# A change to a kernel

A Trainium2 kernel in raw Bass. Each change is traced through the code before it is run; then its result is given, and at the end why.

## The inputs

From the reference program:

~~~python
kernel_name = 'mk_lm_tower_d2_tok_ids1024_r4_09b19f'
~~~

The reference program's inputs, by name, type and shape:

~~~text
x: int32 [2, 1024]
L0_tok_W0: float32 [8000, 512]
L0_tok_W1: float32 [512, 256]
L0_attn_w_qkv: float32 [768, 256]
L0_attn_w_proj: float32 [256, 256]
L0_attn_b_proj: float32 [256]
L0_ffn_router_w: float32 [8, 256]
L0_ffn_router_b: float32 [8]
L0_ffn_gate_up_w: float32 [8, 512, 256]
L0_ffn_gate_up_b: float32 [8, 512]
L0_ffn_down_w: float32 [8, 256, 256]
L0_ffn_down_b: float32 [8, 256]
L1_attn_Wq: float32 [256, 256]
L1_attn_Wk: float32 [256, 256]
L1_attn_Wv: float32 [256, 256]
L1_attn_Wo: float32 [256, 256]
L1_ffn_w1: float32 [1024, 256]
L1_ffn_b1: float32 [1024]
L1_ffn_w2: float32 [256, 1024]
L1_ffn_b2: float32 [256]
~~~

## The kernel

This version passes the check below. Parts that the changes do not touch are left out, as marked.

~~~python
from contextlib import ExitStack
import concourse.bass as bass
from concourse import mybir
F32 = mybir.dt.float32
F32R = mybir.dt.float32r
BF16 = mybir.dt.bfloat16
I32 = mybir.dt.int32
U32 = mybir.dt.uint32
ALU = mybir.AluOpType
ACT = mybir.ActivationFunctionType
AX = mybir.AxisListType
P = 128
# ... lines 13 to 15 left out
def lm_tower(nc, ids, W0, w1_tok, wqkv0, wproj0, bproj0, router_w, router_b, expert_w, gate_up_b,
             down_b, wqkv1, wproj1, w1, b1, w2, b2, out):
    NT = ids.shape[1]
    VOCAB, KD = W0.shape
    D = out.shape[1]
    B = 2
    TB = NT // B
    T = TB * P
    KT = KD // P
    KC = D // P
    H, HD = 16, 16
    G = H // 4
    NG = B * G
    NE = router_w.shape[2]
# ... lines 30 to 42 left out
    scratch = nc.dram_tensor("qk_parts", (2, 2, 3, B * D, T), BF16, kind="Internal").ap()
    with ExitStack() as ctx:
        semaphores = []
        def sem(name):
            semaphores.append(ctx.enter_context(nc.semaphore(name)))
            return semaphores[-1]
        waited = sem("waited")
        def plain(eng):
            eng.sem_inc(waited, 1)
        def sb(name, shape, dt=F32, scope=ctx):
            return scope.enter_context(nc.sbuf_tensor(name, shape, dt))
        ps = ctx.enter_context(nc.psum_tensor("ps", [P, 8, 512], F32))
        h = sb("h", [P, NT, D])
        w1t_sb = sb("w1t_sb", [P, KT, D])
        wqkv_sb = [sb(f"wqkv_sb{n}", [P, KC, 3 * D]) for n in range(2)]
        wproj_sb = [sb(f"wproj_sb{n}", [P, KC, D]) for n in range(2)]
        bproj_sb = sb("bproj_sb", [P, D])
        rw_sb = sb("rw_sb", [P, KC, NE])
        rb_sb = sb("rb_sb", [P, NE])
        gub_sb = sb("gub_sb", [P, NE, 4])
        sgb_sb = sb("sgb_sb", [P, NE, 4])
        upb_sb = sb("upb_sb", [P, NE, 4])
        dnb_sb = sb("dnb_sb", [NE, D])
        w1T = [sb(f"w1T{n}", [P, KC, HC * P], F32R) for n in range(2)]
        w2T = [sb(f"w2T{n}", [P, HC, D], F32R) for n in range(2)]
        b1_sb = sb("b1_sb", [P, HC])
        b2_sb = sb("b2_sb", [P, D])
        ids_sb = sb("ids_sb", [P, NT], I32)
        ident = sb("ident", [P, P])
        identb = sb("identb", [P, P], BF16)
        mask_qk = sb("mask_qk", [P, P], BF16)
# ... lines 74 to 80 stand in the diff
        w_in = {n: sem(f"w_in_{n}") for n in ("tok", "qkv0", "mlp", "rest", "ids")}
        const_made = sem("const_made")
        id_step, ids_ready = sem("id_step"), sem("ids_ready")
        gathered = [ctx.enter_context(nc.semaphore(f"gathered{t}")) for t in range(TB)]
        rows_T, rows_Tc = sem("rows_T"), sem("rows_Tc")
        emb_done, h_ready = sem("emb_done"), sem("h_ready")
        alpha_step, sign_done, eff_done, wT_ps, wT_hi, wT_lo = (
            sem(n) for n in ("alpha_step", "sign_done", "eff_done", "wT_ps", "wT_hi", "wT_lo"))
        W_BLOCKS = [("w1", c, k) for k in range(KC) for c in range(HC)] + \
                   [("w2", k, c) for c in range(HC) for k in range(KC)]
        def embed_phase():
            with ExitStack() as scope:
                rows = sb("rows", [P, TB, KD], scope=scope)
                rowsT = sb("rowsT", [P, 2, KD], scope=scope)
                raw_w1 = sb("raw_w1", [P, HC, D], scope=scope)
                raw_w2 = sb("raw_w2", [P, KC, HC * P], scope=scope)
                sgn_w1 = sb("sgn_w1", [P, HC, D], scope=scope)
                sgn_w2 = sb("sgn_w2", [P, KC, HC * P], scope=scope)
                alpha = sb("alpha", [P, HC + KC], scope=scope)
                idf = sb("idf", [P, NT], scope=scope)
                idn = sb("idn", [P, NT], scope=scope)
                idc = sb("idc", [P, NT], U32, scope=scope)
                tok_scale = sb("tok_scale", [P, NT], scope=scope)
                block = scope.enter_context(nc.Block())
                @block.sync
                def _(sp):
                    sp.dma_start(ids_sb[:], ids).then_inc(w_in["ids"], 16)
# ... lines 108 to 111 left out
                    for dst, src in ((wqkv_sb[1], wqkv1), (wproj_sb[0], wproj0), (wproj_sb[1], wproj1),
                                     (rw_sb, router_w), (gub_sb, gate_up_b), (dnb_sb, down_b),
# ... lines 114 to 118 left out
                def _(pool):
                    for m in (ident, identb, mask_qk, mask_kq):
                        nc.gpsimd.memset(m[:], 0.0).then_inc(const_made, 1)
                    pool.wait_ge(const_made, 1 + 4)
                    for m in (ident, identb):
# ... lines 124 to 129 left out
                    nc.gpsimd.iota(expert_no[:], pattern=[[1, NE]], base=0, channel_multiplier=0,
                                   allow_small_or_imprecise_dtypes=True).then_inc(const_made, 1)
                    pool.wait_ge(ids_ready, 1 + 1)
                    for b in range(B):
# ... lines 134 to 144 left out
                def _(dve):
# ... lines 146 to 151 left out
                    nc.vector.tensor_scalar(tok_scale[:], idf[:], 0.0, float(D) ** 0.5, ALU.not_equal,
                                            ALU.mult).then_inc(id_step, 1)
                    dve.wait_ge(id_step, 1 + 3)
                    nc.vector.tensor_tensor(idn[:], idn[:], idf[:], ALU.add).then_inc(id_step, 1)
# ... lines 156 to 159 left out
                    nc.vector.tensor_reduce(alpha[:, 0:HC], raw_w1[:], AX.X, ALU.add,
                                            apply_absolute_value=True).then_inc(alpha_step, 1)
                    nc.vector.tensor_reduce(alpha[:, HC:HC + KC], raw_w2[:], AX.X, ALU.add,
                                            apply_absolute_value=True).then_inc(alpha_step, 1)
                    dve.wait_ge(alpha_step, 1 + 2)
                    nc.vector.tensor_scalar(alpha[:, 0:HC], alpha[:, 0:HC], 1.0 / D, None,
# ... lines 166 to 178 left out
                    for n, (sg, w, al) in enumerate(parts):
                        dve.wait_ge(sign_done, 1 + 2 + (1 if n < HC else 2))
                        nc.vector.scalar_tensor_tensor(sg, sg, al, w, ALU.mult, ALU.add).then_inc(eff_done, 1)
# ... lines 182 to 190 left out
                    nc.vector.tensor_scalar(upb_sb[:], gub_sb[:], 1.0, None, ALU.add)
                @block.tensor
                def _(pe):
                    pe.wait_ge(const_made, 1 + 9)
                    pe.wait_ge(w_in["tok"], 1 + 16)
                    with pe.Fori(0, B) as b:
                        for t in range(TB + 1):
                            if t < TB:
                                pe.wait_ge(gathered[t], 16 * (b + 1))
                                pe.wait_ge(rows_Tc, 1 + TB * b + max(t - 1, 0))
                                for k in range(KT):
                                    last = nc.tensor.transpose(ps[:, t % 2, k * P:(k + 1) * P],
                                                               rows[:, t, k * P:(k + 1) * P], ident[:])
                                last.then_inc(rows_T, 1)
                            if t >= 1:
                                pe.wait_ge(rows_Tc, 1 + TB * b + t)
                                pe.wait_ge(h_ready, 1 + TB * b + max(t - 2, 0))
                                for k in range(KT):
                                    last = nc.tensor.matmul(ps[:, 2 + (t - 1) % 2, 0:D],
                                                            rowsT[:, (t - 1) % 2, k * P:(k + 1) * P],
                                                            w1t_sb[:, k, :], start=(k == 0), stop=(k == KT - 1))
                                last.then_inc(emb_done, 1)
                    pe.wait_ge(eff_done, 1 + HC + KC + 2)
                    for n in range(len(W_BLOCKS) // 4):
                        if n >= 4:
                            pe.wait_ge(wT_lo, 1 + n - 3)
                        for i in range(4):
                            kind, r, c = W_BLOCKS[4 * n + i]
                            src = (sgn_w1 if kind == "w1" else sgn_w2)[:, r, c * P:(c + 1) * P]
                            last = nc.tensor.transpose(ps[:, 4 + n % 4, i * P:(i + 1) * P], src, ident[:])
                        last.then_inc(wT_ps, 1)
                @block.scalar
                def _(act):
                    act.wait_ge(ids_ready, 1 + 1)
                    with act.Fori(0, B) as b:
                        for t in range(TB + 1):
                            if t < TB:
                                act.wait_ge(rows_T, 1 + TB * b + t + 1)
                                act.wait_ge(emb_done, 1 + TB * b + max(t - 1, 0))
                                nc.scalar.activation(rowsT[:, t % 2, :], ps[:, t % 2, :],
                                                     ACT.Copy).then_inc(rows_Tc, 1)
                            if t >= 1:
                                act.wait_ge(emb_done, 1 + TB * b + t)
                                plain(act)
                                nc.scalar.activation(h[:, b * TB + t - 1, :], ps[:, 2 + (t - 1) % 2, 0:D], ACT.Copy,
                                                     scale=tok_scale[:, bass.ds(b * TB + t - 1, 1)]).then_inc(h_ready, 1)
                    for n in range(len(W_BLOCKS) // 4):
                        act.wait_ge(wT_ps, 1 + n + 1)
# ... lines 239 to 251 stand in the diff
            dve.wait_ge(xn_T, 1 + 4 * n)
            for t in range(TB):
                nc.vector.tensor_scalar(xn[:, t, :], h[:, b * TB + t, :], mv[:, t, 0:1], rsd[:, t:t + 1],
                                        ALU.subtract, ALU.mult).then_inc(xn_done, 1)
        def ln_deviation(act, n):
            act.wait_ge(mv_done, 1 + TB * (n + 1))
            nc.scalar.activation(sd[:], mv[:, :, 1], ACT.Sqrt, bias=eps_sb[:]).then_inc(sd_done, 1)
        def ln_scalar(act, n, dst, banks=(0, 1, 2, 3)):
            for c in range(NC_):
                for k in range(KC):
                    act.wait_ge(xn_T, 1 + 4 * n + KC * c + k + 1)
                    nc.scalar.activation(dst(k, c), ps[:, banks[KC * c + k], :], ACT.Copy).then_inc(xT_done, 1)
        def ln_low_parts(dve, n, x_hl, b, banks=(0, 1, 2, 3)):
            for c in range(NC_):
                for k in range(KC):
                    dve.wait_ge(xT_done, 1 + 4 * n + KC * c + k + 1)
                    cols = slice(b * T + c * 512, b * T + (c + 1) * 512)
                    nc.vector.tensor_tensor(x_hl[1][:, k, cols], ps[:, banks[KC * c + k], :],
                                            x_hl[0][:, k, cols].bitcast(F32), ALU.subtract).then_inc(xlo_done, 1)
        def ln_tensor(pe, n, xn, banks=(0, 1, 2, 3)):
            for c in range(NC_):
                pe.wait_ge(xn_done, 1 + TB * n + 4 * c + 4)
                for k in range(KC):
                    for i in range(4):
                        last = nc.tensor.transpose(ps[:, banks[KC * c + k], i * P:(i + 1) * P],
                                                   xn[:, 4 * c + i, k * P:(k + 1) * P], ident[:])
                    last.then_inc(xn_T, 1)
# ... lines 279 to 283 left out
        def qkv_phase(layer, v_all, stacks):
            with ExitStack() as scope:
                xn = sb(f"xn{layer}", [P, TB, D], scope=scope)
                xT = sb(f"xT{layer}", [P, B, KC, T], scope=scope)
                splits = sb(f"splits{layer}", [P, 2, 3, 512], BF16, scope=scope)
                rest = sb(f"rest{layer}", [P, 2, 512], scope=scope)
# ... lines 290 to 292 left out
                n0, m0 = B * 2 * layer, B * layer
                @block.vector
                def _(dve):
                    for b in range(B):
                        ln_vector(dve, n0 + b, b, xn)
                    with dve.Fori(0, B) as b:
# ... lines 299 to 310 left out
                def _(act):
                    def transposed(b):
                        ln_scalar(act, n0 + b, lambda k, c: xT[:, b, k, c * 512:(c + 1) * 512])
# ... lines 314 to 320 left out
                    def v_out(b):
                        for t in range(TB):
                            act.wait_ge(v_ps, 1 + TB * (m0 + b) + t + 1)
                            nc.scalar.activation(v_all[:, t, b * D:(b + 1) * D], ps[:, 6 + t % 2, 0:D],
                                                 ACT.Copy).then_inc(v_done, 1)
                    ln_deviation(act, n0)
                    transposed(0)
                    ln_deviation(act, n0 + 1)
# ... lines 329 to 334 left out
                def _(pe):
                    def qk(b):
                        m = m0 + b
                        pe.wait_ge(xT_done, 1 + 4 * (n0 + b + 1))
                        for u in range(NF):
                            qk, f, c = u // 4, u // 2 % 2, u % 2
                            pe.wait_ge(qk_r, 1 + max(NF * m + u - 1, 0))
                            for k in range(KC):
                                last = nc.tensor.matmul(ps[:, 4 + u % 2, :],
                                                        wqkv_sb[layer][:, k, qk * D + f * P:qk * D + (f + 1) * P],
# ... lines 345 to 347 left out
                    def v(b):
                        for t in range(TB):
                            pe.wait_ge(v_done, 1 + max(TB * (m0 + b) + t - 1, 0))
                            for k in range(KC):
                                last = nc.tensor.matmul(ps[:, 6 + t % 2, 0:D], xT[:, b, k, t * P:(t + 1) * P],
                                                        wqkv_sb[layer][:, k, 2 * D:3 * D],
                                                        start=(k == 0), stop=(k == KC - 1))
                            last.then_inc(v_ps, 1)
                    if layer == 0:
# ... lines 357 to 359 left out
                    ln_tensor(pe, n0, xn)
                    qk(0)
                    ln_tensor(pe, n0 + 1, xn)
# ... lines 363 to 366 left out
                def _(sp):
                    for b in range(B):
                        m = m0 + b
                        for u in range(NF):
                            qk, f, c = u // 4, u // 2 % 2, u % 2
                            sp.wait_ge(qk_lo, 1 + NF * m + u + 1)
                            dst = scratch[layer, qk, :, b * D + f * P:b * D + (f + 1) * P, c * 512:(c + 1) * 512]
# ... lines 374 to 377 left out
                        if b == 0:
                            load_stack(sp, layer, 0, 0, stacks)
                if layer == 0:
                    @block.gpsimd
                    def _(pool):
                        pool.wait_ge(w_in["rest"], 1 + 16 * 10)
                        with pool.Fori(0, B) as b:
                            pool.wait_ge(xn_done, 1 + TB * (b + 1))
                            for t in range(TB):
                                nc.gpsimd.tensor_tensor(h[:, b * TB + t, :], h[:, b * TB + t, :], bproj_sb[:],
                                                        ALU.add).then_inc(res_bias, 1)
# ... lines 389 to 392 left out
        def load_stack(sp, layer, it, i, stacks):
            for qk, parts in ((0, Q_PARTS), (1, K_PARTS)):
                for r, part in enumerate(parts):
                    src = scratch[layer, qk, part, bass.ds(it * CW, CW), :]
                    sp.dma_start(stacks[r * HD:(r + 1) * HD, i, qk, :, :],
                                 src.rearrange("(j d) t -> d j t", d=HD)).then_inc(stack_in[layer][i], 16)
        def make_vg(pool, layer, vg):
            nc.gpsimd.memset(vg[:], 0.0).then_inc(vg_made, 1)
            pool.wait_ge(vg_made, 1 + 2 * layer + 1)
            nc.gpsimd.memset(vg[:, :, :, :, HD:HD + 1], 1.0).then_inc(vg_made, 1)
            pool.wait_ge(vg_made, 1 + 2 * layer + 2)
# ... lines 404 to 446 left out
        def pe_token_major(pe, n, qc, bank, oT):
            pe.wait_ge(oT_done, 1 + QC * n + qc + 1)
            pe.wait_ge(attn_done, 1 + QC * n + qc)
            for i in range(4):
                last = nc.tensor.transpose(ps[:, bank, i * P:(i + 1) * P], oT[:, i * P:(i + 1) * P], ident[:])
            last.then_inc(o_ps, 1)
        def dve_norm(dve, layer, n, it, qc, bank, dsum, rden, attn):
            o = ps[:, bank, :].rearrange("p (i j c) -> p i j c", i=4, j=4)
            dve.wait_ge(o_ps, 1 + QC * n + qc + 1)
            nc.vector.tensor_scalar(dsum[:], o[:, :, :, HD], 1e-9 if layer == 0 else 0.0, None,
                                    ALU.add).then_inc(dsum_done, 1)
# ... lines 458 to 466 left out
        def reach(n):
            return 1 + (max(n, 0) if isinstance(n, int) else n)
        def values_used(n, u, size):
            if u >= size:
                return NS * n + UNITS[u - size][0] + 1
            return 0 if isinstance(n, int) and n == 0 else NS * (n - 1) + UNITS[u - size + NU][0] + 1
# ... lines 473 to 494 left out
        def softplus_attention(v_all, stacks, attn):
            LAG, NP = 7, 10
            TAIL = NP + 1
            with ExitStack() as scope:
# ... lines 499 to 572 left out
                def _(pool):
# ... lines 574 to 576 left out
                    def step(it, rnd, i, s):
# ... lines 578 to 581 left out
                        if s == TAIL and not (isinstance(it, int) and it >= NG - 2):
# ... lines 583 to 585 left out
        at_ps, at_done, proj_ps, proj_done = sem("at_ps"), sem("at_done"), sem("proj_ps"), sem("proj_done")
        def proj_phase(layer, attn):
            with ExitStack() as scope:
                attnT = sb(f"attnT{layer}", [P, 2, KC, 512], scope=scope)
                block = scope.enter_context(nc.Block())
                NQ = NT // 4
                @block.tensor
                def _(pe):
                    for n in range(NQ + 1):
                        if n < NQ:
                            for k in range(KC):
                                pe.wait_ge(at_done, 1 + KC * (NQ * layer + max(n - 1, 0)))
                                for i in range(4):
                                    b, t = n * 4 // TB, n * 4 % TB + i
                                    src = attn[:, t, b * D + k * P:b * D + (k + 1) * P]
                                    last = nc.tensor.transpose(ps[:, KC * (n % 2) + k, i * P:(i + 1) * P], src, ident[:])
                                last.then_inc(at_ps, 1)
                        if n >= 1:
                            pe.wait_ge(at_done, 1 + KC * (NQ * layer + n))
                            for i in range(4):
                                t = (n - 1) * 4 + i
                                pe.wait_ge(proj_done, 1 + NT * layer + max(t - 3, 0))
                                for k in range(KC):
                                    last = nc.tensor.matmul(ps[:, 4 + t % 4, 0:D],
                                                            attnT[:, (n - 1) % 2, k, i * P:(i + 1) * P],
                                                            wproj_sb[layer][:, k, :], start=(k == 0), stop=(k == KC - 1))
                                last.then_inc(proj_ps, 1)
                @block.scalar
                def _(act):
                    for n in range(NQ):
                        for k in range(KC):
                            act.wait_ge(at_ps, 1 + KC * (NQ * layer + n) + k + 1)
                            act.wait_ge(proj_ps, 1 + NT * layer + 4 * max(n - 1, 0))
                            nc.scalar.activation(attnT[:, n % 2, k, :], ps[:, KC * (n % 2) + k, :],
# ... lines 620 to 629 stand in the diff
        gu_ps, sig_done, up_done, g_done, ga_done, a_done, ah_done, al_done, dn_ps, dn_done = (
            sem(n) for n in ("gu_ps", "sig_done", "up_done", "g_done", "ga_done", "a_done", "ah_done", "al_done",
                             "dn_ps", "dn_done"))
        rT_ps, rT_done = sem("rT_ps"), sem("rT_done")
        wh_done, wl_done = sem("wh_done"), sem("wl_done")
        ew_in = [sem("ew_in0"), sem("ew_in1")]
        NCH = NT // 4
        GUC = KC * 2 * KC * P
        WC = GUC + 2 * D
        def products(dst, lhs, rhs, n_k, stop=True):
            terms = [(k, a, b) for k in range(n_k) for a, b in ((0, 0), (1, 0), (0, 1))]
            for n, (k, a, b) in enumerate(terms):
                last = nc.tensor.matmul(dst, lhs(a, k), rhs(b, k), start=(n == 0), stop=(n == len(terms) - 1))
            return last
        def over_experts(eng, hidden, down, split):
            def expert(e, rnd, par, last):
                for c in range(NCH):
                    if c < NCH - 1:
                        hidden(e, par, c + 1)
                    elif not last:
                        hidden(e + 1, 1 - par, 0)
                    if c == 1 and not last:
                        split(e + 1, rnd + par, 1 - par)
                    down(e, par, c)
            with eng.Fori(0, NE // 2 - 1) as rnd:
                for par in range(2):
                    expert(2 * rnd + par, rnd, par, False)
            expert(NE - 2, NE // 2 - 1, 0, False)
            expert(NE - 1, NE // 2 - 1, 1, True)
        def nothing(*_):
            pass
        def experts_phase():
            with ExitStack() as scope:
                xn = sb("ffn_xn", [P, TB, D], scope=scope)
                x_hl = [sb(f"ffn_x{n}", [P, KC, NT * P], F32R, scope=scope) for n in range(2)]
                rw_hl = [sb(f"rw{n}", [P, KC, NE], F32R, scope=scope) for n in range(2)]
# ... lines 666 to 672 left out
                rs = sb("rs", [P, NT, NE], scope=scope)
                top_v = sb("top_v", [P, NT, NE], scope=scope)
                top_i = sb("top_i", [P, NT, NE], U32, scope=scope)
                top_f = sb("top_f", [P, NT, NE], scope=scope)
                gap = sb("gap", [P, 4, NT], scope=scope)
                pick = sb("pick", [P, NT, NE], scope=scope)
                cw = sb("cw", [P, NT, NE], scope=scope)
                cwT = sb("cwT", [NE, NCH, 512], scope=scope)
                rT = sb("rT", [NE, NCH, 512], scope=scope)
# ... lines 682 to 685 left out
                def rows_bc(ap):
                    return ap.rearrange("p (t o) -> p t o", o=1).to_broadcast((P, NT, NE))
                @block.sync
                def _(sp):
                    for e in range(2):
                        sp.dma_start(raw[:, e, :], expert_w[e, :, :]).then_inc(ew_in[e], 16)
                    with sp.Fori(0, NE // 2 - 1) as rnd:
# ... lines 693 to 696 left out
                def _(pool):
                    def split(e, rnd, par):
                        pool.wait_ge(wh_done, 1 + e + 1)
                        nc.gpsimd.tensor_tensor(w_hl[1][:, par, :], raw[:, par, :],
                                                w_hl[0][:, par, :].bitcast(F32), ALU.subtract).then_inc(wl_done, 1)
                    def hidden(e, par, c):
                        for hc in range(2):
                            pool.wait_ge(ah_done, 1 + 2 * (NCH * e + c) + hc + 1)
                            nc.gpsimd.tensor_tensor(a_hl[1][:, c % 2, hc, :], a_sb[:, hc, :],
                                                    a_hl[0][:, c % 2, hc, :].bitcast(F32),
                                                    ALU.subtract).then_inc(al_done, 1)
                    split(0, 0, 0)
                    hidden(0, 0, 0)
                    over_experts(pool, hidden, nothing, split)
                @block.vector
                def _(dve):
                    def hidden(e, par, c):
                        for hc in range(2):
                            w = 2 * (NCH * e + c) + hc
                            dve.wait_ge(gu_ps, 1 + w + 1)
                            nc.vector.tensor_scalar(upc[:, hc, :], ps[:, 2 * hc + 1, :], upb_sb[:, e, 2 + hc:3 + hc],
                                                    -6.0, ALU.add, ALU.max).then_inc(up_done, 1)
                            dve.wait_ge(sig_done, 1 + w + 1)
                            nc.vector.tensor_scalar(gc[:, hc, :], ps[:, 2 * hc, :], gub_sb[:, e, hc:hc + 1],
                                                    -7.0, ALU.add, ALU.max).then_inc(g_done, 1)
                            dve.wait_ge(g_done, 1 + w + 1)
                            nc.vector.scalar_tensor_tensor(gc[:, hc, :], gc[:, hc, :], 7.0, sig[:, hc, :],
                                                           ALU.min, ALU.mult).then_inc(ga_done, 1)
                            dve.wait_ge(ga_done, 1 + w + 1)
                            dve.wait_ge(up_done, 1 + w + 1)
# ... lines 727 to 733 stand in the diff
                            nc.vector.scalar_tensor_tensor(h[:, tile, :], ps[:, 4 + t, 0:D],
# ... lines 735 to 743 stand in the diff
                    nc.vector.tensor_tensor(rw_hl[1][:], rw_sb[:], rw_hl[0][:].bitcast(F32),
                                            ALU.subtract).then_inc(rw_split, 1)
                    def step(ins, k):
                        ins.then_inc(r_step, 1)
                        dve.wait_ge(r_step, 1 + k)
                    dve.wait_ge(r_ps, 1 + NCH)
                    step(nc.vector.tensor_tensor(
                        rs[:], ps[:, 7, 0:NT * NE].rearrange("p (t e) -> p t e", e=NE),
                        rb_sb[:].rearrange("p (o e) -> p o e", o=1).to_broadcast((P, NT, NE)), ALU.add), 1)
                    dve.sem_inc(dn_done, 4)
                    for t in range(NT):
                        nc.vector.max(top_v[:, t, :], rs[:, t, :]).then_inc(r_step, 1)
                    dve.wait_ge(r_step, 1 + 1 + NT)
                    nc.vector.tensor_tensor(gap[:, 0, :], top_v[:, :, 1], top_v[:, :, 0],
                                            ALU.subtract).then_inc(top_done, 1)
                    for t in range(NT):
                        nc.vector.max_index(top_i[:, t, :], top_v[:, t, :], rs[:, t, :]).then_inc(r_step, 1)
                    dve.wait_ge(r_step, 1 + 1 + 2 * NT)
                    k = 1 + 2 * NT
                    step(nc.vector.tensor_copy(top_f[:], top_i[:]), k + 1)
                    dve.wait_ge(cw_exp, 1 + 1)
                    step(nc.vector.tensor_scalar(gap[:, 2, :], gap[:, 1, :], 1.0, None, ALU.add), k + 2)
                    step(nc.vector.reciprocal(gap[:, 2, :], gap[:, 2, :]), k + 3)
                    step(nc.vector.tensor_tensor(gap[:, 3, :], gap[:, 1, :], gap[:, 2, :], ALU.mult), k + 4)
                    numbers = expert_no[:].rearrange("p (o e) -> p o e", o=1).to_broadcast((P, NT, NE))
                    step(nc.vector.tensor_tensor(cw[:], numbers, rows_bc(top_f[:, :, 0]), ALU.is_equal), k + 5)
                    step(nc.vector.tensor_tensor(pick[:], numbers, rows_bc(top_f[:, :, 1]), ALU.is_equal), k + 6)
                    step(nc.vector.tensor_tensor(cw[:], cw[:], rows_bc(gap[:, 2, :]), ALU.mult), k + 7)
# ... lines 772 to 782 stand in the diff
                        act.wait_ge(ew_in[par], 1 + 16 * (rnd + 1))
                        if not isinstance(e, int) or e > 0:
                            act.wait_ge(dn_ps, 1 + 4 * NCH * (e - 1))
                        nc.scalar.activation(w_hl[0][:, par, :], raw[:, par, :], ACT.Copy).then_inc(wh_done, 1)
                    def hidden(e, par, c):
                        for hc in range(2):
                            w = 2 * (NCH * e + c) + hc
                            act.wait_ge(gu_ps, 1 + w + 1)
                            act.wait_ge(ga_done, reach(w - 1))
                            plain(act)
                            nc.scalar.activation(sig[:, hc, :], ps[:, 2 * hc, :], ACT.Sigmoid,
                                                 bias=sgb_sb[:, e, hc:hc + 1], scale=1.702).then_inc(sig_done, 1)
                            act.wait_ge(a_done, 1 + w + 1)
                            act.wait_ge(dn_ps, reach(4 * (NCH * e + c - 1)))
                            nc.scalar.activation(a_hl[0][:, c % 2, hc, :], a_sb[:, hc, :],
                                                 ACT.Copy).then_inc(ah_done, 1)
                    nc.scalar.activation(rw_hl[0][:], rw_sb[:], ACT.Copy).then_inc(rw_split, 1)
                    def transposed(b):
                        ln_scalar(act, B + b, lambda k, c: x_hl[0][:, k, b * T + c * 512:b * T + (c + 1) * 512],
                                  LN_BANKS[b])
                    ln_deviation(act, B)
                    transposed(0)
                    split(0, 0, 0)
                    ln_deviation(act, B + 1)
                    hidden(0, 0, 0)
                    transposed(1)
                    for n in range(NCH):
                        act.wait_ge(rT_ps, 1 + n + 1)
                        nc.scalar.activation(rT[:, n, :], ps[0:NE, 4 + n % 3, :], ACT.Copy).then_inc(rT_done, 1)
                    act.wait_ge(top_done, 1 + 1)
                    nc.scalar.activation(gap[:, 1, :], gap[:, 0, :], ACT.Exp).then_inc(cw_exp, 1)
                    over_experts(act, hidden, nothing, split)
                    for n in range(NCH):
                        act.wait_ge(cwT_ps, 1 + n + 1)
                        nc.scalar.activation(cwT[:, n, :], ps[0:NE, n, :], ACT.Copy).then_inc(cwT_done, 1)
                @block.tensor
                def _(pe):
                    def hidden(e, par, c):
                        if c == 0:
                            pe.wait_ge(wh_done, 1 + e + 1)
                            pe.wait_ge(wl_done, 1 + e + 1)
                        for hc in range(2):
                            pe.wait_ge(g_done, reach(2 * (NCH * e + c) + hc - 1))
                            for gu in range(2):
                                f = gu * 2 * P + hc * P
# ... lines 828 to 834 stand in the diff
                            products(ps[:, 4 + t, 0:D], lambda x, k: a_hl[x][:, c % 2, k, t * P:(t + 1) * P],
                                     lambda x, k: dnw[x][:, par, k, :], 2).then_inc(dn_ps, 1)
                    ln_tensor(pe, B, xn, LN_BANKS[0])
                    pe.wait_ge(xlo_done, 1 + 4)
                    hidden(0, 0, 0)
                    ln_tensor(pe, B + 1, xn, LN_BANKS[1])
                    pe.wait_ge(xlo_done, 1 + 8)
                    pe.wait_ge(rw_split, 1 + 2)
                    for n in range(NCH + 1):
                        if n < NCH:
                            pe.wait_ge(rT_done, 1 + max(n - 2, 0))
                            products(ps[0:NE, 4 + n % 3, :], lambda x, k: rw_hl[x][:, k, :],
                                     lambda x, k: x_hl[x][:, k, n * 512:(n + 1) * 512], KC).then_inc(rT_ps, 1)
                        if n >= 1:
                            pe.wait_ge(rT_done, 1 + n)
                            for t in range(4 * n - 4, 4 * n):
                                last = nc.tensor.transpose(ps[:, 7, t * NE:(t + 1) * NE],
# ... lines 852 to 871 stand in the diff
        M_END = 14
        def maxes_after(u):
            return range(NM * min(u, M_END) // M_END, NM * min(u + 1, M_END) // M_END)
        am_ps, am_done, am_all, mT_ps, m_step, m_out = (
            sem(n) for n in ("am_ps", "am_done", "am_all", "mT_ps", "m_step", "m_out"))
        sb_ps, p_done, ones_done = sem("sb_ps"), sem("p_done"), sem("ones_done")
        def softmax_attention(v_all, stacks, attn):
            LAG, NP = 8, 10
            MAX_BANKS = (4, 5, 7)
            TAIL = NP + 1
            with ExitStack() as scope:
                probs = sb("probs", [P, NP, 2, 512], scope=scope)
                vg = sb("vg1", [P, 3, TB, 4, 32], scope=scope)
                oT = sb("oT1", [P, 512], scope=scope)
                dsum = sb("dsum1", [P, 4, 4], scope=scope)
                rden = sb("rden1", [P, 4, 4], scope=scope)
                mx1 = sb("mx1", [P, 4, TB], scope=scope)
                mx2 = sb("mx2", [P, 4, TB], scope=scope)
                m_rest = sb("m_rest", [4 * TB, P], scope=scope)
                m_parts = sb("m_parts", [4 * TB, 3, P], BF16, scope=scope)
                block = scope.enter_context(nc.Block())
                def last(it):
                    return isinstance(it, int) and it == NG - 1
                @block.sync
                def _(sp):
                    def send_maxima(n, i):
                        sp.wait_ge(m_step, 1 + 4 * (n + 1))
# ... lines 899 to 911 left out
                def _(pe):
                    def maxes(n, i, units):
                        for w in units:
                            j, t, k0, keys = MAXES[w]
                            diag = k0 + keys == (t + 1) * P
                            if w == 0 and not (isinstance(n, int) and n == 0):
# ... lines 918 to 926 left out
                    def max_rows(n):
                        pe.wait_ge(am_all, 1 + n + 1)
                        nc.tensor.transpose(ps[0:4 * TB, MAX_BANKS[0], 0:P], mx1[:].rearrange("p j t -> p (j t)"),
                                            ident[:]).then_inc(mT_ps, 1)
# ... lines 931 to 1013 left out
                    make_vg(pool, 1, vg)
                    for it in range(NG):
                        pool.wait_ge(pv_done, 1 + NS * (NG + max(it - 2, 0)))
                        copy_values(it, it % 3, vg, v_all)
        hid_ps, hid_f, hid_hi, hid_lo, mo_ps, mo_done, b2_done, stored = (
            sem(n) for n in ("hid_ps", "hid_f", "hid_hi", "hid_lo", "mo_ps", "mo_done", "b2_done", "stored"))
        HB_ = (0, 1, 4, 5)
        def mlp_phase():
            with ExitStack() as scope:
                xn = sb("mlp_xn", [P, TB, D], scope=scope)
                x_hl = [sb(f"mlp_x{n}", [P, KC, NT * P], F32R, scope=scope) for n in range(2)]
                hid = sb("hid", [P, 4, 512], scope=scope)
                hT = [sb(f"hT{n}", [P, 2, HC, 512], F32R, scope=scope) for n in range(2)]
                block = scope.enter_context(nc.Block())
                LN_BANKS = ((0, 1, 2, 3), (2, 3, 6, 7))
                n0 = 3 * B
                @block.vector
                def _(dve):
                    def hidden(c):
                        for f in range(HC):
                            dve.wait_ge(hid_hi, 1 + c * HC + f + 1)
                            nc.vector.tensor_tensor(hT[1][:, c % 2, f, :], hid[:, f % 4, :],
                                                    hT[0][:, c % 2, f, :].bitcast(F32), ALU.subtract).then_inc(hid_lo, 1)
                    def output(c):
                        dve.wait_ge(b2_done, 1 + NT)
                        for t in range(4):
                            w = 4 * c + t
# ... lines 1041 to 1049 stand in the diff
                        if c < NCH - 1:
                            hidden(c + 1)
                        output(c)
                @block.gpsimd
                def _(pool):
                    with pool.Fori(0, B) as b:
                        pool.wait_ge(xn_done, 1 + TB * (b + n0 + 1))
                        for t in range(TB):
                            nc.gpsimd.tensor_tensor(h[:, b * TB + t, :], h[:, b * TB + t, :], b2_sb[:],
                                                    ALU.add).then_inc(b2_done, 1)
                @block.scalar
                def _(act):
                    def hidden(c):
                        for f in range(HC):
                            w = c * HC + f
                            act.wait_ge(hid_ps, 1 + w + 1)
                            act.wait_ge(hid_lo, reach(w - 3))
                            nc.scalar.activation(hid[:, f % 4, :], ps[:, HB_[f % 4], :],
                                                 ACT.Gelu, bias=b1_sb[:, f:f + 1]).then_inc(hid_f, 1)
                            act.wait_ge(hid_f, 1 + w + 1)
                            act.wait_ge(mo_ps, reach(4 * (c - 1)))
                            nc.scalar.activation(hT[0][:, c % 2, f, :], hid[:, f % 4, :], ACT.Copy).then_inc(hid_hi, 1)
                    def transposed(b):
                        ln_scalar(act, n0 + b, lambda k, c: x_hl[0][:, k, b * T + c * 512:b * T + (c + 1) * 512],
                                  LN_BANKS[b])
                    ln_deviation(act, n0)
                    transposed(0)
                    ln_deviation(act, n0 + 1)
                    hidden(0)
                    transposed(1)
                    for c in range(1, NCH):
                        hidden(c)
                @block.tensor
                def _(pe):
# ... lines 1084 to 1088 left out
                    def output(c):
                        pe.wait_ge(hid_lo, 1 + (c + 1) * HC)
                        for t in range(4):
                            pe.wait_ge(mo_done, reach(4 * c + t - 1))
                            products(ps[:, 6 + t % 2, 0:D], lambda x, f: hT[x][:, c % 2, f, t * P:(t + 1) * P],
                                     lambda x, f: w2T[x][:, f, :], HC).then_inc(mo_ps, 1)
                    ln_tensor(pe, n0, xn, LN_BANKS[0])
                    pe.wait_ge(xlo_done, 1 + 4 * (B + 1))
                    hidden(0)
                    ln_tensor(pe, n0 + 1, xn, LN_BANKS[1])
                    for c in range(NCH):
                        if c < NCH - 1:
                            if c == 0:
                                pe.wait_ge(xlo_done, 1 + 4 * (B + 2))
# ... lines 1103 to 1105 left out
                def _(sp):
                    with sp.Fori(0, NT) as w:
                        sp.wait_ge(mo_done, 1 + w + 1)
                        sp.dma_start(out[bass.ds(w * P, P), :], h[:, w, :]).then_inc(stored, 16)
                    sp.wait_ge(stored, 1 + 16 * NT)
# ... lines 1111 to 1132 left out
        for layer in range(2):
            with ExitStack() as scope:
                v_all = attn = sb(f"v_attn{layer}", [P, TB, B * D], scope=scope)
                stacks = sb(f"stacks{layer}", [P, 3, 2, 4, T], BF16, scope=scope)
                qkv_phase(layer, v_all, stacks)
                if layer == 0:
# ... lines 1139 to 1141 left out
                proj_phase(layer, attn)
            if layer == 0:
# ... lines 1144 to 1146 left out
def kernel(**inputs):
# ... lines 1148 to 1151 left out
    D = 256
# ... lines 1153 to 1159 left out
    dn = a["L0_ffn_down_w"].transpose(0, 2, 1).reshape(8, 2, P, D).transpose(0, 2, 1, 3).reshape(8, P, 512)
# ... lines 1161 to 1185 left out
    out = nc.dram_tensor("out", (tokens, D), F32, kind="ExternalOutput").ap()
    lm_tower(nc, *args, out)
    r = run_bass_kernel_spmd(nc, [{f"in_{k}": v for k, v in arrays.items()}], core_ids=[0])
    return r.results[0]["out"].reshape(*a["x"].shape, D)
~~~

## The check

Each version is built for the chip and then run in the instruction-level simulator with its race detector on. The run must end, and the outputs must be finite and agree with the reference within bounds. A version can fail by a data race, a semaphore race, a deadlock, NaN or inf, wrong values, a read of memory that it has not written, or a refusal by the build. The simulator fills memory that was never written with NaN and refuses most reads of bytes that still belong to an earlier tile.

## Change 1, to the kernel above

~~~diff
--- before.py
+++ after.py
@@ -74,7 +74,7 @@
         mask_kq = sb("mask_kq", [P, P], BF16)
         expert_no = sb("expert_no", [P, NE])
         eps_sb = sb("eps_sb", [P, 1])
-        stats = sb("stats", [P, TB, 6])
+        stats = sb("stats", [P, NT, 6])
         mv = sb("mv", [P, TB, 2])
         sd = sb("sd", [P, TB])
         rsd = sb("rsd", [P, TB])
@@ -239,13 +239,13 @@
                         nc.scalar.activation(w_dst(0, n), ps[:, 4 + n % 4, :], ACT.Copy).then_inc(wT_hi, 1)
         st_done, mv_done, sd_done, rsd_done, xn_done, xn_T, xT_done, xlo_done = (
             sem(n) for n in ("st_done", "mv_done", "sd_done", "rsd_done", "xn_done", "xn_T", "xT_done", "xlo_done"))
-        def ln_vector(dve, n, b, xn):
+        def ln_vector(dve, n, b, xn, known=False):
             for t in range(TB):
-                nc.vector.bn_stats(stats[:, t, :], h[:, b * TB + t, :]).then_inc(st_done, 1)
+                if not known:
+                    nc.vector.bn_stats(stats[:, b * TB + t, :], h[:, b * TB + t, :]).then_inc(st_done, 1)
             for t in range(TB):
                 dve.wait_ge(st_done, 1 + TB * n + t + 1)
-                plain(dve)
-                nc.vector.bn_aggr(mv[:, t, :], stats[:, t, :]).then_inc(mv_done, 1)
+                nc.vector.bn_aggr(mv[:, t, :], stats[:, b * TB + t, :]).then_inc(mv_done, 1)
             dve.wait_ge(sd_done, 1 + n + 1)
             nc.vector.reciprocal(rsd[:], sd[:]).then_inc(rsd_done, 1)
             dve.wait_ge(rsd_done, 1 + n + 1)
@@ -620,10 +620,14 @@
                                                  ACT.Copy).then_inc(at_done, 1)
                 @block.vector
                 def _(dve):
-                    for t in range(NT):
-                        dve.wait_ge(proj_ps, 1 + NT * layer + t + 1)
-                        nc.vector.tensor_tensor(h[:, t, :], h[:, t, :], ps[:, 4 + t % 4, 0:D],
-                                                ALU.add).then_inc(proj_done, 1)
+                    for t in range(NT + 1):
+                        if t < NT:
+                            dve.wait_ge(proj_ps, 1 + NT * layer + t + 1)
+                            nc.vector.tensor_tensor(h[:, t, :], h[:, t, :], ps[:, 4 + t % 4, 0:D],
+                                                    ALU.add).then_inc(proj_done, 1)
+                        if t >= 1:
+                            dve.wait_ge(proj_done, 1 + NT * layer + t)
+                            nc.vector.bn_stats(stats[:, t - 1, :], h[:, t - 1, :]).then_inc(st_done, 1)
         rw_split, r_ps, r_step, top_done, cw_exp, cw_done, cwT_ps, cwT_done, db_ps, db_done = (
             sem(n) for n in ("rw_split", "r_ps", "r_step", "top_done", "cw_exp", "cw_done", "cwT_ps", "cwT_done",
                              "db_ps", "db_done"))
@@ -727,7 +731,15 @@
                             dve.wait_ge(al_done, reach(w - 1))
                             nc.vector.scalar_tensor_tensor(a_sb[:, hc, :], upc[:, hc, :], 8.0, gc[:, hc, :],
                                                            ALU.min, ALU.mult).then_inc(a_done, 1)
+                    def biases():
+                        for w in range(NT // 2):
+                            dve.wait_ge(db_ps, 1 + w + 1)
+                            nc.vector.tensor_tensor(h[:, 2 * w:2 * w + 2, :], h[:, 2 * w:2 * w + 2, :],
+                                                    ps[:, w % 4, :].rearrange("p (t d) -> p t d", t=2),
+                                                    ALU.add).then_inc(db_done, 1)
                     def down(e, par, c):
+                        if isinstance(e, int) and (e, c) == (NE - 1, NCH - 1):
+                            biases()
                         for t in range(4):
                             tile = 4 * c + t
                             dve.wait_ge(dn_ps, 1 + 4 * (NCH * e + c) + t + 1)
@@ -735,9 +747,9 @@
                                                            cw[:, tile, e:e + 1] if isinstance(e, int) else
                                                            cw[:, tile, bass.ds(e, 1)],
                                                            h[:, tile, :], ALU.mult, ALU.add).then_inc(dn_done, 1)
-                    ln_vector(dve, B, 0, xn)
+                    ln_vector(dve, B, 0, xn, known=True)
                     ln_low_parts(dve, B, x_hl, 0, LN_BANKS[0])
-                    ln_vector(dve, B + 1, 1, xn)
+                    ln_vector(dve, B + 1, 1, xn, known=True)
                     hidden(0, 0, 0)
                     ln_low_parts(dve, B + 1, x_hl, 1, LN_BANKS[1])
                     dve.wait_ge(rw_split, 1 + 1)
@@ -772,11 +784,6 @@
                     step(nc.vector.tensor_tensor(pick[:], pick[:], rows_bc(gap[:, 3, :]), ALU.mult), k + 8)
                     nc.vector.tensor_tensor(cw[:], cw[:], pick[:], ALU.add).then_inc(cw_done, 1)
                     over_experts(dve, hidden, down, nothing)
-                    for w in range(NT // 2):
-                        dve.wait_ge(db_ps, 1 + w + 1)
-                        nc.vector.tensor_tensor(h[:, 2 * w:2 * w + 2, :], h[:, 2 * w:2 * w + 2, :],
-                                                ps[:, w % 4, :].rearrange("p (t d) -> p t d", t=2),
-                                                ALU.add).then_inc(db_done, 1)
                 @block.scalar
                 def _(act):
                     def split(e, rnd, par):
@@ -828,7 +835,24 @@
                                 last = products(ps[:, 2 * hc + gu, :], lambda x, k: guw[x][:, par, k, f:f + P],
                                                 lambda x, k: x_hl[x][:, k, c * 512:(c + 1) * 512], KC)
                             last.then_inc(gu_ps, 1)
+                    def biases():
+                        pe.wait_ge(cw_done, 1 + 1)
+                        pe.wait_ge(g_done, 1 + 2 * NCH * NE)
+                        for n in range(NCH):
+                            for t in range(4):
+                                last = nc.tensor.transpose(ps[0:NE, n, t * P:(t + 1) * P], cw[:, 4 * n + t, :], ident[:])
+                            last.then_inc(cwT_ps, 1)
+                        for w in range(NT // 2):
+                            pe.wait_ge(cwT_done, 1 + NCH)
+                            pe.wait_ge(db_done, 1 + max(w - 3, 0))
+                            for t in range(2):
+                                last = nc.tensor.matmul(ps[:, w % 4, t * D:(t + 1) * D],
+                                                        cwT[:, w // 2, (2 * (w % 2) + t) * P:(2 * (w % 2) + t + 1) * P],
+                                                        dnb_sb[:], start=True, stop=True)
+                            last.then_inc(db_ps, 1)
                     def down(e, par, c):
+                        if isinstance(e, int) and (e, c) == (NE - 1, NCH - 1):
+                            biases()
                         pe.wait_ge(al_done, 1 + 2 * (NCH * e + c) + 2)
                         for t in range(4):
                             pe.wait_ge(dn_done, 1 + 4 * (NCH * e + c) + t + 1)
@@ -852,20 +876,6 @@
                                                            rT[:, n - 1, t % 4 * P:(t % 4 + 1) * P], ident[0:NE, 0:NE])
                             last.then_inc(r_ps, 1)
                     over_experts(pe, hidden, down, nothing)
-                    pe.wait_ge(cw_done, 1 + 1)
-                    pe.wait_ge(g_done, 1 + 2 * NCH * NE)
-                    for n in range(NCH):
-                        for t in range(4):
-                            last = nc.tensor.transpose(ps[0:NE, n, t * P:(t + 1) * P], cw[:, 4 * n + t, :], ident[:])
-                        last.then_inc(cwT_ps, 1)
-                    for w in range(NT // 2):
-                        pe.wait_ge(cwT_done, 1 + NCH)
-                        pe.wait_ge(db_done, 1 + max(w - 3, 0))
-                        for t in range(2):
-                            last = nc.tensor.matmul(ps[:, w % 4, t * D:(t + 1) * D],
-                                                    cwT[:, w // 2, (2 * (w % 2) + t) * P:(2 * (w % 2) + t + 1) * P],
-                                                    dnb_sb[:], start=True, stop=True)
-                        last.then_inc(db_ps, 1)
         MAXES = [(j, t, k0, min(512, (t + 1) * P - k0)) for n in range(TB // 2) for j in range(4)
                  for t in (n, TB - 1 - n) for k0 in range(0, (t + 1) * P, 512)]
         NM = len(MAXES)
@@ -1041,9 +1051,9 @@
                             dve.wait_ge(mo_ps, 1 + w + 1)
                             nc.vector.tensor_tensor(h[:, w, :], h[:, w, :], ps[:, 6 + t % 2, 0:D],
                                                     ALU.add).then_inc(mo_done, 1)
-                    ln_vector(dve, n0, 0, xn)
+                    ln_vector(dve, n0, 0, xn, known=True)
                     ln_low_parts(dve, n0, x_hl, 0, LN_BANKS[0])
-                    ln_vector(dve, n0 + 1, 1, xn)
+                    ln_vector(dve, n0 + 1, 1, xn, known=True)
                     hidden(0)
                     ln_low_parts(dve, n0 + 1, x_hl, 1, LN_BANKS[1])
                     for c in range(NCH):
~~~

### Trace

**Step 1. Hunks in order.**
- `stats` grows from `[P, TB, 6]` to `[P, NT, 6]`, which adds TB·6·4 bytes per partition (192 for TB = 8).
- `ln_vector` gains `known`, indexes `stats[:, b * TB + t, :]` and loses `plain(dve)`.
- The `proj_phase` DVE loop becomes `range(NT + 1)`. It waits on `proj_done` and runs `bn_stats` one tile late, incrementing `st_done`.
- The experts DVE program gains `biases()`, called at the start of `down` for `(NE - 1, NCH - 1)`. It touches `h`, banks 0 to 3, `db_ps` and `db_done`.
- Both `ln_vector` calls in experts take `known=True`.
- The DVE bias loop after `over_experts` goes.
- The experts PE program gains `biases()` at the same place: `cw`, `cwT`, `dnb_sb`, banks 0 to 3, `cwT_ps`, `cwT_done`, `db_ps`.
- The PE tail after `over_experts` goes.
- The MLP's `ln_vector` calls take `known=True`.

The numbers below take NT = 16, TB = 8, B = 2, NCH = 4, NE = 8.

**Step 2. Do the `st_done` counts still match?** qkv layer 0 runs n = 0, 1 with `known=False`, giving 16 increments. proj layer 0 adds 16, to 32. Experts n = 2 waits `1 + 16 + t + 1`, the count after proj's tile t. n = 3 waits `1 + 24 + t + 1`, for tile 8 + t, and reads `stats[:, 8 + t, :]`. qkv layer 1 has n = 4, 5 (33 to 48), proj layer 1 reaches 64, and the MLP has n = 6, 7, waiting counts 49 to 64. First, middle and last trips agree.

**Step 3. Is proj's `bn_stats` given finished sums?** At t = 1 the wait is `1 + NT * layer + 1`, so the add of tile 0 has completed. At t = 16 no add is issued and the wait needs all 16. Tile t − 1 is thus read after its own completed add, closed by `dve.wait_ge(proj_done, 1 + NT * layer + t)`.

**Step 4. Does `h` change between these statistics and their use?** In the printed lines the `bproj_sb` add sits in the layer 0 qkv phase, before proj. In experts, `h` is first written by `down` or `biases`, after both norms. In the MLP, GpSimd adds `b2_sb` only after `xn_done` reaches `1 + TB * (b + n0 + 1)`, and output tiles come later still. The statistics stay current. The calling lines 1139 to 1146 are not fully printed.

**Step 5. `mv` reuse with no `bn_stats` between the norms.** Norm n = 3 overwrites `mv`, which norm 2's `tensor_scalar` ops read. `ln_low_parts` stands between; its `xT_done` waits follow transposes that wait for all of `xn_done`. ACT's read of `mv` is closed by the `sd_done` wait. The removed `plain(dve)` only incremented `waited`; the `st_done` wait remains in front of `bn_aggr`. Whether the builder needed that separate instruction is not shown.

**Step 6. Can the moved bias work deadlock?** On PE, expert 7 at c = 2 issues hidden(3), then down(2), and then down(3) enters `biases()`. It waits `g_done` ≥ 1 + 64. DVE issues hidden(7, 3) before down(7, 2), so that count arrives. ACT's last hidden needs `a_done` and `dn_ps` ≥ `1 + 4 * (28 + 3 - 1)` = 121, that is, chunks through index 29, which PE has issued. ACT then leaves `over_experts` and runs the four `cwT` copies. PE gets `cwT_done` = 5, fills the banks and raises `db_ps`; DVE, after down(7, 2), enters its own `biases()`. No edge points back to down(7, 3), so the cycle does not exist.

**Step 7. Banks 0 to 3.** The last gate read of banks 0 and 2 increments `g_done`. The last up read of bank 3 is issued on DVE before that gate op, and the Trainium skill's PSUM page calls the VectorE queue strict FIFO. PE's `hidden` already rests on the same pair through `g_done`. ACT's sigmoid precedes via `sig_done`. Matmuls wait for `cwT_done`, and w = 4 waits `db_done` ≥ 2, freeing bank 0. Nothing else touches these banks then, since `down` uses banks 4 and up.

**Step 8. DVE neighbours: `h` before the biases.** down(7, 2) writes tiles 8 to 11. Bias w = 4 reads tiles 8 and 9 after `db_ps` ≥ 6. PE raises that only after `db_done` ≥ 2, and the w = 0 add completes behind the `down` ops in the FIFO. A chain through PE therefore exists here, as it does for w = 5.

**Step 9. DVE neighbours: `h` after the biases.** The loop ends with w = 6 writing `h[:, 12:14, :]` and w = 7 writing `h[:, 14:16, :]`, each with `.then_inc(db_done, 1)`. The next DVE ops are down(7, 3): tile 12 waits `dn_ps` ≥ 1 + 124 + 1 = 126 and then reads `h[:, 12, :]` as an operand; tiles 13 to 15 follow.

What orders the w = 6 write before that read? The `db_done` waits are all on PE, `1 + max(w - 3, 0)`, and the largest, w = 7, is 5, meaning adds 0 to 3. Nobody waits for counts 7 or 8. Does `dn_ps` carry it? PE's down(7, 3) waits `al_done` ≥ 65 and `dn_done` ≥ `1 + 124 + t + 1`. With the extra 4 from `dve.sem_inc(dn_done, 4)`, that means down(7, 2)'s tiles, issued before the biases. PE can therefore finish the product before add 6 or 7 completes, and `dn_ps` proves nothing about them.

**Step 10. Is program order enough?** The Trainium skill's VectorE page warns that the drain does not make a same-engine read-after-write safe, and that a semaphore is one thing that does. It also reports that one intervening op removed the staleness measured, and here w = 7 lies between w = 6 and tile 12; for tile 14, two ops lie between. That observation concerns values on the chip and adds no ordering edge. The same change places a `proj_done` wait before `bn_stats` although another add intervenes. In the earlier placement no op of this phase read `h` after the bias adds, so no such wait was needed.

**Step 11. Remaining places.** `cw` is complete through `cw_done`, and `dnb_sb` and `ident` were ready phases earlier. Adding the bias before the last chunk changes only fp32 rounding order. The `stats` growth is small.

**Step 12. Weighing.** Counts, values and progress hold. The one open place is `h` tiles 12 to 15: written by bias adds 6 and 7, then read and rewritten by the last `down` with no wait between. The program gives that order on every schedule, so a race detector that asks for a semaphore on a VectorE read-after-write should report it. The remaining doubts are a detector that accepts queue order, and the dropped `plain(dve)`. The forecast is a data race.

Verdict before the run: it fails with a data race (chance of passing: 20 in 100).

### Result

The version failed with a data race.

~~~text
RaceCondition: Single-core race (core 0)
READ(h) without proper synchronization with prior op WRITE(h) which is DVE instruction #1007, but this READ is only synchronized with DVE instructions through #1004.
Prior Instruction I-5653 : DVE TensorTensor wait:S[db_ps]>=8 out=[dt.float32@h_set+3072:[[4096, 128], [1, 512]]] in=[dt.float32@h_set+3072:[[4096, 128], [1, 512]], dt.float32@ps_set+1024:[[4096, 128], [1, 512]]] op=AluOpType.add  update:S[db_done]++1
Current Instruction I-5657 : DVE TensorScalarPtr wait:S[dn_ps]>=126 out=[dt.float32@h_set+3072:[[4096, 128], [1, 256]]] in=[dt.float32@ps_set+2048:[[4096, 128], [1, 256]], dt.float32@cw_set+103:[[128, 128], [1, 1]], dt.float32@h_set+3072:[[4096, 128], [1, 256]]] op0=AluOpType.mult reverse0=False op1=AluOpType.add reverse1=False apply_transpose=False is_tensor_scalar_addr=False is_scalar_tensor_tensor=True is_tensor_tensor_scan=False negate_second_output=False  update:S[dn_done]++1
~~~

## Trying a fix

Step 9 found this fault: I-5653, DVE #1007, is its w = 6 add at `h_set+3072`, tile 12; I-5657 is tile 12's `down`. PE's `db_done` wait reaches only #1004. A DVE wait for all eight adds after `biases()` covers tiles 12 to 15.

~~~diff
--- before.py
+++ after.py
@@ -741,4 +741,5 @@
                         if isinstance(e, int) and (e, c) == (NE - 1, NCH - 1):
                             biases()
+                            dve.wait_ge(db_done, 1 + NT // 2)
                         for t in range(4):
                             tile = 4 * c + t
~~~

The wait asks for `db_done` 9, the base 1 plus eight adds, so adds 6 and 7 are complete before tiles 12 to 15 are touched. Those adds need only `db_ps`, which PE raises without waiting for down(7, 3), so no cycle arises. The report's #1004 shows the chain that also covers adds 4 and 5. The remaining risk is a hidden fault in layer 1 or the MLP, where the moved statistics have yet to be confirmed. Chance of passing: 90 in 100.

The patched version passed the check.

The run confirms that the wait for 9 removes the reported race and that no fault hidden behind it fails this check; the patched version was not run on a chip. It cures the fault and keeps the change. Tiles 12 and 13 need only add 6, so their overlap with add 7 is given up. "The report's #1004 shows the chain that also covers adds 4 and 5" is false: #1004 is add 3, and adds 4 and 5 are #1005 and #1006, beyond it. They touch tiles 8 to 11, which down(7, 3) leaves alone. No hunk was tested alone.

## Why change 1 failed

The rule comes from the message: a VectorE read of `h` needs a wait or an explicit drain behind the earlier VectorE write, and queue order does not count. Before the change the adds stood after `over_experts`, and nothing later in that DVE program read `h`.

On a chip, add w = 7 lies between the pair, and the VectorE page reports that one intervening DVE op removed the measured staleness. Harm is therefore unlikely.

The trace in hindsight. Step 9 decided it. Recounted: 65 for `g_done`, 121 for ACT's `dn_ps` wait, 65 for `al_done`, 32 and 64 for `st_done`. Step 10's doubt is settled for this checker: an intervening op is not accepted as order. Step 8's chain through PE is enough for it, since the patched version passes with no further wait before the adds: add 4 follows add 0 by way of `db_ps`, and add 0 was issued after down(7, 2). The `plain(dve)` dropped in step 5 drew no refusal and stays dropped in the patched version. Steps 4 and 5 rested partly on left-out lines or unseen builder behaviour.

To carry over. When a block of updates moves from the end of an engine's program to before other work on the same buffer, check that its last increments are waited on, directly or through another engine, or that an explicit drain of that engine follows them, before that engine next reads what those updates wrote; a reuse wait lagging several trips behind, as `max(w - 3, 0)` does, leaves the final updates uncovered.
